# Four transformer layers with attention and mixtures of experts over 32 sequences

A Trainium2 kernel in raw Bass, and a series of changes to it. Each change is traced through the code, then its result is given.

The kernel keeps all weights in SBUF and runs a loop of 8 groups on every engine, each group holding 4 sequences of 128 tokens by 128 features. The sync engine loads inputs, the tensor engine does projections, scores, transposes and expert products, the scalar engine does exponentials, activations and about half of the PSUM evacuation, the vector engine does normalization, routing and residuals, and GpSimd does the `pow` of the normalization and the stores. The eight PSUM banks form four rings of two (`s1`, `s2`, `o`, `g`), and the tensor, scalar and vector engines replay each ring's fills in the same order (the scalar engine leaves out `o`), the last two calling `skip` for most banks that the other takes. Order between engines, and between dependent vector steps, comes from semaphores: `filled` and `taken` counts for the rings, named signals such as `ln_ready`, and `settle` for steps that follow each other on the vector engine. `Tally` adds the per-group totals times the group index to every count, and the totals come from a first build of the program.

## The inputs

The reference program's inputs, by name, type and shape:

~~~text
x: float32 [32, 128, 128]
ctx_1024: float32 [32, 128, 128]
L0_xattn_Wq: float32 [128, 128]
L0_xattn_Wk: float32 [128, 128]
L0_xattn_Wv: float32 [128, 128]
L0_xattn_Wo: float32 [128, 128]
L0_xattn_bq: float32 [128]
L0_xattn_bk: float32 [128]
L0_xattn_bv: float32 [128]
L0_xattn_bo: float32 [128]
L0_ffn_gate_w: float32 [8, 128]
L0_ffn_w1: float32 [8, 512, 128]
L0_ffn_w2: float32 [8, 128, 512]
L1_xattn_Wq: float32 [128, 128]
L1_xattn_bq: float32 [128]
L1_xattn_Wk: float32 [128, 128]
L1_xattn_bk: float32 [128]
L1_xattn_Wv: float32 [128, 128]
L1_xattn_bv: float32 [128]
L1_xattn_Wo: float32 [128, 128]
L1_xattn_bo: float32 [128]
L1_ffn_Wr: float32 [8, 128]
L1_ffn_W1: float32 [8, 512, 128]
L1_ffn_b1: float32 [8, 512]
L1_ffn_W2: float32 [8, 128, 512]
L1_ffn_b2: float32 [8, 128]
L2_xattn_Wq1: float32 [16, 128, 8]
L2_xattn_Wk1: float32 [16, 128, 8]
L2_xattn_Wv1: float32 [16, 128, 8]
L2_xattn_bv1: float32 [16, 8]
L2_xattn_Wq2: float32 [16, 128, 8]
L2_xattn_Wk2: float32 [16, 128, 8]
L2_xattn_Wv2: float32 [16, 128, 8]
L2_xattn_bv2: float32 [16, 8]
L2_xattn_g1: float32 [128]
L2_xattn_be1: float32 [128]
L2_xattn_g2: float32 [128]
L2_xattn_be2: float32 [128]
L2_xattn_g3: float32 [128]
L2_xattn_be3: float32 [128]
L2_xattn_Wf1: float32 [128, 512]
L2_xattn_bf1: float32 [512]
L2_xattn_Wf2: float32 [512, 128]
L2_xattn_bf2: float32 [128]
L2_ffn_rW1: float32 [64, 128]
L2_ffn_rb1: float32 [64]
L2_ffn_ln_g: float32 [64]
L2_ffn_ln_b: float32 [64]
L2_ffn_rW2: float32 [8, 64]
L2_ffn_rb2: float32 [8]
L2_ffn_qW: float32 [8, 128, 128]
L2_ffn_qb: float32 [8, 128]
L2_ffn_kW: float32 [8, 128, 128]
L2_ffn_kb: float32 [8, 128]
L2_ffn_vW: float32 [8, 128, 128]
L2_ffn_vb: float32 [8, 128]
L2_ffn_oW: float32 [8, 128, 128]
L2_ffn_ob: float32 [8, 128]
L3_xattn_q_w: float32 [128, 128]
L3_xattn_q_b: float32 [128]
L3_xattn_k_w: float32 [128, 128]
L3_xattn_k_b: float32 [128]
L3_xattn_v_w: float32 [128, 128]
L3_xattn_v_b: float32 [128]
L3_xattn_o_w: float32 [128, 128]
L3_xattn_o_b: float32 [128]
L3_ffn_router_kernel_DE: float32 [128, 8]
L3_ffn_kernel_gating_EDF: float32 [8, 128, 256]
L3_ffn_kernel_up_EDF: float32 [8, 128, 256]
L3_ffn_kernel_down_EFD: float32 [8, 256, 128]
~~~

## The kernel

This version passes the check below.

~~~python
from contextlib import ExitStack
import numpy as np
import concourse.bass as bass
from concourse import mybir
F32 = mybir.dt.float32
BF16 = mybir.dt.bfloat16
ALU = mybir.AluOpType
ACT = mybir.ActivationFunctionType
AX = mybir.AxisListType
P = 128
NSEQ = 32
NB = 4
GROUPS = NSEQ // NB
NT = NB * P
H = 16
D = P // H
BANDS = 4
HB = H // BANDS
NE = 8
SCALE = float(D) ** -0.5
EPS = 1e-5
WINDOW = 64
NORMS = 12
NEG = -1e30
CH = 4
CH3 = 2
class Tally:
    def __init__(self, totals, base):
        self.totals, self.base, self.n = totals, base, {}
    def next(self, name, k=1):
        self.n[name] = self.n.get(name, 0) + k
        return self.at(name, self.n[name])
    def at(self, name, n):
        return self.base * self.totals.get(name, 0) + n
class Ring:
    def __init__(self, tally, name, banks):
        self.tally, self.name, self.banks, self.used = tally, name, banks, []
        self.count = {"act": 0, "dve": 0}
    def fill(self, consumer):
        n = len(self.used)
        self.count[consumer] += 1
        self.used.append((consumer, self.count[consumer]))
        old = self.taken(n - len(self.banks)) if n >= len(self.banks) else None
        return self.banks[n % len(self.banks)], self.tally.at(f"{self.name}_filled", n + 1), self.taken(n), old
    def taken(self, n):
        who, count = self.used[n]
        name = f"{self.name}_taken_{who}"
        return name, self.tally.at(name, count)
RINGS = {"s1": (0, 1), "s2": (2, 3), "o": (4, 5), "g": (6, 7)}
SIGNALS = [f"{r}_{s}" for r in RINGS for s in ("filled", "taken_act", "taken_dve")] + [
    "ln_ready",
    "split_ready",
    "weighed",
    "r_ready",
    "router_in",
    "router_exp",
    "wts_ready",
    "var_ready",
    "rstd_ready",
    "out_ready",
    "dve_step"]
PROJ = ["L0q", "L0k", "L0v", "L0o", "L1q", "L1k", "L1v", "L1o", "L2q1", "L2k1", "L2v1", "L2q2", "L2k2",
        "L2v2", "L3q", "L3qs", "L3k", "L3ks", "L3v", "L3o"] + [f"E{m}{e}" for e in range(NE) for m in "qkvo"]
COLS = ["L0q", "L0k", "L1q", "L1k", "L3q", "L3qs", "L3k", "L3ks"] + [f"E{m}{e}" for e in range(NE) for m in "qk"] \
    + [f"f1{c}" for c in range(CH)] + [f"b1{e}{c}" for e in range(NE) for c in range(CH)]
ROWS = ["L0v", "L0o", "L1v", "L1o", "L2v1", "L2v2", "L3v", "L3o", "g1", "be1", "g2", "be2", "g3", "be3",
        "bf2"] + [f"Ev{e}" for e in range(NE)]
def build(nc, A, out, totals):
    with ExitStack() as ctx:
        def sb(name, shape, dt=F32):
            return ctx.enter_context(nc.sbuf_tensor(name, shape, dt))
        sem = {n: ctx.enter_context(nc.semaphore(n)) for n in SIGNALS}
        weights_in = ctx.enter_context(nc.semaphore("weights_in"))
        x_in = ctx.enter_context(nc.semaphore("x_in"))
        staged_used = ctx.enter_context(nc.semaphore("staged_used"))
        stored = ctx.enter_context(nc.semaphore("stored"))
        consts_set = ctx.enter_context(nc.semaphore("consts_set"))
        bank = [ctx.enter_context(nc.psum_tensor(f"bank{i}", [P, 512], F32)) for i in range(8)]
        wproj = sb("wproj", [P, len(PROJ), P])
        wf = {n: sb(n, [P, s]) for n, s in (("w1_0", NE * 512), ("w2_0", NE * CH * P), ("w1_1", NE * 512),
                                           ("w2_1", NE * CH * P), ("gate_3", NE * 256), ("up_3", NE * 256),
                                           ("down_3", NE * CH3 * P), ("wf1", 512), ("wf2", CH * P))}
        router = sb("router", [P, 3, NE])
        rw1 = sb("rw1", [P, P // 2])
        rw2 = sb("rw2", [P // 2, NE])
        cols = sb("cols", [P, len(COLS)])
        rows = sb("rows", [P, len(ROWS), P])
        rrow = sb("rrow", [P, 3, P // 2])
        rb2 = sb("rb2", [P, NE])
        ebias = sb("ebias", [NE, 2, P])
        rope = sb("rope", [P, 2, P])
        ident = sb("ident", [P, P])
        identb = sb("identb", [P, 2, P], BF16)
        masks = sb("masks", [P, 4, P], BF16)
        band = sb("band", [P, HB])
        tri = sb("tri", [P, NE, NE])
        x_st = sb("x_st", [P, NB, P])
        c_st = sb("c_st", [P, NB, P])
        x_tok = sb("x_tok", [P, NB, P])
        out_tok = sb("out_tok", [P, NB, P])
        h_tok = sb("h_tok", [P, NB, P])
        hh_tok = sb("hh_tok", [P, NB, P])
        ctxT = sb("ctxT", [P, NT])
        hT = sb("hT", [P, NT])
        stats = sb("stats", [P, NB, 6])
        mv = sb("mv", [P, NB, 2])
        rstd = sb("rstd", [P, NB])
        power = sb("power", [P, NB])
        qf = sb("qf", [P, NT])
        kf = sb("kf", [P, NT])
        qs = sb("qs", [P, NT])
        ks = sb("ks", [P, NT])
        qb = sb("qb", [P, NT], BF16)
        qm = sb("qm", [P, HB, NT])
        km = sb("km", [P, HB, NT], BF16)
        vaug = sb("vaug", [P, NB, H, D + 1])
        mx = sb("mx", [P, NB, H], BF16)
        ex = sb("ex", [P, 2, HB, P])
        rden = sb("rden", [P, NB, H])
        att_tok = sb("att_tok", [P, NB, P])
        attT = sb("attT", [P, NT])
        hid = sb("hid", [P, 2, CH, NT])
        sg = sb("sg", [P, 2, NT])
        logit = sb("logit", [P, NB, NE])
        lmax = sb("lmax", [P, NB])
        cmp1 = sb("cmp1", [P, NB, NE, NE])
        cmp2 = sb("cmp2", [P, NB, NE, NE])
        top = sb("top", [P, NB, NE])
        lex = sb("lex", [P, NB, NE])
        wts = sb("wts", [P, NB, NE])
        wtsT = sb("wtsT", [NE, NT])
        lsum = sb("lsum", [P, NB])
        r_full = sg[:, 0, :].rearrange("p (b f) -> p b f", b=NB)
        r_tok = r_full[:, :, 0:P // 2]
        rT = qs[0:P // 2, :]
        loads = [(wproj, A["wproj"]), (router, A["router"]), (rw1, A["rw1"]), (rw2, A["rw2"]), (cols, A["cols"]),
                 (rope, A["rope"]), (ident, A["ident"]), (identb, A["identb"]), (masks, A["masks"]),
                 (band, A["band"]), (ebias, A["ebias"])] + [(wf[n], A[n]) for n in wf]
        spread = [(rows, A["rows"]), (rrow, A["rrow"]), (rb2, A["rb2"]), (tri, A["tri"])]
        n_loads = len(loads) + len(spread)
        x_dram = A["x"].rearrange("(g b) t f -> g t b f", b=NB)
        c_dram = A["ctx"].rearrange("(g b) t f -> g t b f", b=NB)
        o_dram = out.rearrange("(g b) t f -> g t b f", b=NB)
        def W(name):
            return wproj[:, PROJ.index(name), :]
        def col(name):
            return cols[:, COLS.index(name):COLS.index(name) + 1]
        def over_seqs(ap):
            return ap.unsqueeze(1).to_broadcast([P, NB, ap.shape[1]])
        def row(name):
            return over_seqs(rows[:, ROWS.index(name), :])
        def b4(ap):
            return ap.rearrange("p (b t) -> p b t", b=NB)
        block = ctx.enter_context(nc.Block())
        counted = {}
        @block.sync
        def _(sp):
            for dst, src in loads:
                sp.dma_start(dst[:], src).then_inc(weights_in, 16)
            for dst, src in spread:
                sp.dma_start(dst[:], src.unsqueeze(0).to_broadcast(list(dst.shape))).then_inc(weights_in, 16)
            with sp.Fori(0, GROUPS) as g:
                sp.wait_ge(staged_used, g * 2)
                sp.dma_start(x_st[:], x_dram[g]).then_inc(x_in, 16)
                sp.dma_start(c_st[:], c_dram[g]).then_inc(x_in, 16)
        @block.gpsimd
        def _(pool):
            pool.memset(vaug[:], 1.0).then_inc(consts_set, 1)
            pool.memset(power[:], -0.5).then_inc(consts_set, 1)
            pool.memset(sg[:], 0.0).then_inc(consts_set, 1)
            pool.wait_ge(consts_set, 3)
            with pool.Fori(0, GROUPS) as g:
                t = Tally(totals, g)
                for _ in range(NORMS):
                    pool.wait_ge(sem["var_ready"], t.next("var_ready"))
                    nc.gpsimd.tensor_tensor(rstd[:], rstd[:], power[:], ALU.pow).then_inc(sem["rstd_ready"], 1)
                pool.wait_ge(sem["out_ready"], g + 1)
                pool.dma_start(o_dram[g], out_tok[:]).then_inc(stored, 16)
            pool.wait_ge(stored, 16 * GROUPS)
        @block.tensor
        def _(pe):
            pe.wait_ge(weights_in, 16 * n_loads)
            pe.wait_ge(consts_set, 3)
            with pe.Fori(0, GROUPS) as g:
                t = Tally(totals, g)
                ring = {n: Ring(t, n, b) for n, b in RINGS.items()}
                pe.wait_ge(sem["out_ready"], g)
                def open_bank(name, consumer):
                    b, _, taken, old = ring[name].fill(consumer)
                    if old:
                        pe.wait_ge(sem[old[0]], old[1])
                    return bank[b], taken
                def wait_taken(taken):
                    pe.wait_ge(sem[taken[0]], taken[1])
                def to_T(src, ready, rows_=P):
                    pe.wait_ge(sem[ready[0]], ready[1])
                    ps, taken = open_bank("g", "act")
                    for b in range(NB):
                        mm = nc.tensor.transpose(ps[0:rows_, b * P:(b + 1) * P], src[:, b, :], ident[:])
                    mm.then_inc(sem["g_filled"], 1)
                    wait_taken(taken)
                def project(w, src):
                    ps, taken = open_bank("g", "act")
                    nc.tensor.matmul(ps[:], w, src[:], start=True, stop=True).then_inc(sem["g_filled"], 1)
                    return taken
                def by_token(w, src, n, k=P):
                    ps, taken = open_bank("g", "dve")
                    for b in range(NB):
                        mm = nc.tensor.matmul(ps[:, b * n:(b + 1) * n], src[0:k, b * P:(b + 1) * P], w,
                                              start=True, stop=True)
                    mm.then_inc(sem["g_filled"], 1)
                    return taken
                def attention(q, k, v, srcT, kvT, mask, rot):
                    for name, src in [(q, srcT), (k, kvT)] + ([(q + "s", srcT), (k + "s", kvT)] if rot else []):
                        taken = project(W(name), src)
                    wait_taken(taken)
                    wait_taken(by_token(W(v), kvT, P))
                    pe.wait_ge(sem["split_ready"], t.next("split_ready"))
                    units = [(b, j) for b in range(NB) for j in range(BANDS)]
                    o_bank, max_taken, exp_taken = {}, {}, {}
                    def scores(b, j):
                        p, s = slice(32 * j, 32 * j + 32), slice(b * P, (b + 1) * P)
                        ps, max_taken[b, j] = open_bank("s1", "dve")
                        mm = nc.tensor.matmul(ps[:], qb[p, s], km[p, :, s], start=True, stop=mask is None)
                        if mask is not None:
                            mm = nc.tensor.matmul(ps[:], identb[:, 0, :], masks[:, 2 * mask, :].unsqueeze(1)
                                                  .to_broadcast([P, HB, P]), start=False, stop=True)
                        mm.then_inc(sem["s1_filled"], 1)
                    def scores_t(b, j):
                        p, s = slice(32 * j, 32 * j + 32), slice(b * P, (b + 1) * P)
                        ps, exp_taken[b, j] = open_bank("s2", "act")
                        nc.tensor.matmul(ps[:], kf[p, s], qm[p, :, s], start=True, stop=False)
                        if mask is not None:
                            nc.tensor.matmul(ps[:], identb[:, 0, :], masks[:, 2 * mask + 1, :].unsqueeze(1)
                                             .to_broadcast([P, HB, P]), start=False, stop=False)
                        wait_taken(max_taken[b, j])
                        for i in range(HB):
                            h = HB * j + i
                            mm = nc.tensor.matmul(ps[:, i * P:(i + 1) * P], mx[:, b, h:h + 1].to_broadcast([P, P]),
                                                  identb[:, 1, :], start=False, stop=i == HB - 1)
                        mm.then_inc(sem["s2_filled"], 1)
                    def weigh(n, b, j):
                        if j == 0:
                            o_bank[b] = open_bank("o", "dve")
                        wait_taken(exp_taken[b, j])
                        for i in range(HB):
                            h = HB * j + i
                            mm = nc.tensor.matmul(o_bank[b][0][:, h * (D + 1):(h + 1) * (D + 1)], ex[:, n % 2, i, :],
                                                  vaug[:, b, h, :], start=True, stop=True)
                        mm.then_inc(sem["weighed"], 1)
                    for n in range(len(units) + 2):
                        if n < len(units):
                            scores(*units[n])
                        if 1 <= n <= len(units):
                            scores_t(*units[n - 1])
                        if n >= 2:
                            weigh(n - 2, *units[n - 2])
                    return o_bank[NB - 1][1]
                def out_proj(w, attended):
                    to_T(att_tok, attended)
                    by_token(w, attT, P)
                def experts(w1, w2, chunks, kinds):
                    taken = {}
                    def first(e):
                        for c in range(chunks):
                            for w, who in zip(w1, kinds):
                                ps, taken[e] = open_bank("s1", who)
                                at = (e * chunks + c) * P
                                nc.tensor.matmul(ps[:], w[:, at:at + P], hT[:], start=True, stop=True)\
                                    .then_inc(sem["s1_filled"], 1)
                    def second(e):
                        wait_taken(taken[e])
                        ps, _ = open_bank("s2", "dve")
                        for b in range(NB):
                            for c in range(chunks):
                                at = (e * chunks + c) * P
                                mm = nc.tensor.matmul(ps[:, b * P:(b + 1) * P], hid[:, e % 2, c, b * P:(b + 1) * P],
                                                      w2[:, at:at + P], start=c == 0, stop=c == chunks - 1)
                        mm.then_inc(sem["s2_filled"], 1)
                    return first, second
                def mixture(w1, w2, chunks, kinds):
                    first, second = experts(w1, w2, chunks, kinds)
                    for e in range(NE + 1):
                        if e < NE:
                            first(e)
                        if e:
                            second(e - 1)
                def expert_biases(k):
                    to_T(wts, ("wts_ready", t.next("wts_ready")), NE)
                    by_token(ebias[:, k, :], wtsT, P, NE)
                def to_hT():
                    to_T(h_tok, ("ln_ready", t.next("ln_ready")))
                pe.wait_ge(x_in, g * 32 + 32)
                ps, taken = open_bank("g", "act")
                for b in range(NB):
                    mm = nc.tensor.transpose(ps[:, b * P:(b + 1) * P], c_st[:, b, :], ident[:])
                mm.then_inc(sem["g_filled"], 1)
                wait_taken(taken)
                pe.sem_inc(staged_used, 1)
                to_hT()
                out_proj(W("L0o"), attention("L0q", "L0k", "L0v", hT, ctxT, 0, False))
                to_hT()
                by_token(router[:, 0, :], hT, NE)
                mixture([wf["w1_0"]], wf["w2_0"], CH, ["act"])
                to_hT()
                out_proj(W("L1o"), attention("L1q", "L1k", "L1v", hT, ctxT, None, False))
                to_hT()
                by_token(router[:, 1, :], hT, NE)
                expert_biases(0)
                mixture([wf["w1_1"]], wf["w2_1"], CH, ["act"])
                to_hT()
                attention("L2q1", "L2k1", "L2v1", hT, hT, 0, False)
                to_hT()
                attention("L2q2", "L2k2", "L2v2", hT, ctxT, None, False)
                to_hT()
                first, second = experts([wf["wf1"]], wf["wf2"], CH, ["act"])
                first(0)
                second(0)
                to_hT()
                by_token(rw1[:], hT, P // 2)
                to_T(r_full, ("r_ready", t.next("r_ready")))
                by_token(rw2[:], rT, NE, P // 2)
                expert_biases(1)
                for e in range(NE):
                    out_proj(W(f"Eo{e}"), attention(f"Eq{e}", f"Ek{e}", f"Ev{e}", hT, hT, None, False))
                to_hT()
                out_proj(W("L3o"), attention("L3q", "L3k", "L3v", hT, ctxT, 1, True))
                to_hT()
                by_token(router[:, 2, :], hT, NE)
                mixture([wf["gate_3"], wf["up_3"]], wf["down_3"], CH3, ["act", "dve"])
            counted["pe"] = (t, ring)
        @block.scalar
        def _(act):
            act.wait_ge(weights_in, 16 * n_loads)
            act.wait_ge(consts_set, 3)
            with act.Fori(0, GROUPS) as g:
                t = Tally(totals, g)
                ring = {n: Ring(t, n, b) for n, b in RINGS.items()}
                def take(name):
                    b, full, _, _ = ring[name].fill("act")
                    act.wait_ge(sem[name + "_filled"], full)
                    return bank[b]
                def skip(name, n=1):
                    for _ in range(n):
                        ring[name].fill("dve")
                def evacuate(dst, parts=P):
                    ps = take("g")
                    nc.scalar.activation(dst, ps[0:parts, :], ACT.Copy).then_inc(sem["g_taken_act"], 1)
                def attention(bias, rot, q, k):
                    for dst, name in [(qf, q), (kf, k)] + ([(qs, q + "s"), (ks, k + "s")] if rot else []):
                        ps = take("g")
                        if bias:
                            ins = nc.scalar.activation(dst[:], ps[:], ACT.Identity, bias=col(name))
                        else:
                            ins = nc.scalar.activation(dst[:], ps[:], ACT.Copy)
                        ins.then_inc(sem["g_taken_act"], 1)
                    skip("g")
                    for n in range(NB * BANDS):
                        skip("s1")
                        ps = take("s2")
                        before = t.n.get("weighed", 0)
                        if before >= 2:
                            act.wait_ge(sem["weighed"], t.at("weighed", before - 1))
                        t.next("weighed")
                        ins = nc.scalar.activation(ex[:, n % 2, :, :], ps[:].rearrange("p (i q) -> p i q", i=HB),
                                                   ACT.Exp, scale=SCALE)
                        ins.then_inc(sem["s2_taken_act"], 1)
                def out_proj():
                    evacuate(attT[:])
                    skip("g")
                def gates(times=1):
                    skip("g")
                    for _ in range(times):
                        act.wait_ge(sem["router_in"], t.next("router_in"))
                        nc.scalar.activation(lex[:], logit[:], ACT.Exp)\
                            .then_inc(sem["router_exp"], 1)
                def mixture(func, ne, biases=None):
                    for e in range(ne):
                        for c in range(CH):
                            ps = take("s1")
                            kw = {"bias": col(biases(e, c))} if biases else {}
                            ins = nc.scalar.activation(hid[:, e % 2, c, :], ps[:], func, **kw)
                            ins.then_inc(sem["s1_taken_act"], 1)
                        skip("s2")
                def expert_biases():
                    evacuate(wtsT[:], NE)
                    skip("g")
                evacuate(ctxT[:])
                evacuate(hT[:])
                attention(True, False, "L0q", "L0k")
                out_proj()
                evacuate(hT[:])
                gates()
                mixture(ACT.Relu, NE)
                evacuate(hT[:])
                attention(True, False, "L1q", "L1k")
                out_proj()
                evacuate(hT[:])
                gates()
                expert_biases()
                mixture(ACT.Gelu, NE, lambda e, c: f"b1{e}{c}")
                evacuate(hT[:])
                attention(False, False, "L2q1", "L2k1")
                evacuate(hT[:])
                attention(False, False, "L2q2", "L2k2")
                evacuate(hT[:])
                mixture(ACT.Relu, 1, lambda e, c: f"f1{c}")
                evacuate(hT[:])
                skip("g")
                evacuate(rT[:], P // 2)
                gates()
                expert_biases()
                for e in range(NE):
                    attention(True, False, f"Eq{e}", f"Ek{e}")
                    out_proj()
                evacuate(hT[:])
                attention(True, True, "L3q", "L3k")
                out_proj()
                evacuate(hT[:])
                gates(2)
                multiplied = []
                for e in range(NE):
                    for c in range(CH3):
                        ps = take("s1")
                        multiplied.append(ring["s1"].fill("dve")[2])
                        n = e * CH3 + c
                        if n >= 2:
                            act.wait_ge(sem[multiplied[n - 2][0]], multiplied[n - 2][1])
                        nc.scalar.activation(sg[:, n % 2, :], ps[:], ACT.Silu).then_inc(sem["s1_taken_act"], 1)
                    skip("s2")
            counted["act"] = (t, ring)
        @block.vector
        def _(dve):
            dve.wait_ge(weights_in, 16 * n_loads)
            dve.wait_ge(consts_set, 3)
            with dve.Fori(0, GROUPS) as g:
                t = Tally(totals, g)
                ring = {n: Ring(t, n, b) for n, b in RINGS.items()}
                def settle(ins, name="dve_step"):
                    ins.then_inc(sem[name], 1)
                    dve.wait_ge(sem[name], t.next(name))
                def settle_taken(ins, taken):
                    ins.then_inc(sem[taken[0]], 1)
                    dve.wait_ge(sem[taken[0]], taken[1])
                def take(name):
                    b, full, taken, _ = ring[name].fill("dve")
                    dve.wait_ge(sem[name + "_filled"], full)
                    return bank[b], taken
                def skip(name, n=1):
                    for _ in range(n):
                        taken = ring[name].fill("act")[2]
                    return taken
                def normalize(src, dst, n=P, gain=None, shift=None, relu=False):
                    for b in range(NB):
                        ins = nc.vector.bn_stats(stats[:, b, :], src[:, b, :])
                    settle(ins)
                    nc.vector.memset(rstd[:], 0.0)
                    for b in range(NB):
                        ins = nc.vector.bn_aggr(mv[:, b, :], stats[:, b, :])
                    settle(ins)
                    nc.vector.tensor_scalar(rstd[:], mv[:, :, 1], EPS, None, ALU.add)\
                        .then_inc(sem["var_ready"], 1)
                    t.next("var_ready")
                    dve.wait_ge(sem["rstd_ready"], t.next("rstd_ready"))
                    for b in range(NB):
                        ins = nc.vector.tensor_scalar(dst[:, b, :], src[:, b, :], mv[:, b, 0:1], rstd[:, b:b + 1],
                                                      ALU.subtract, ALU.mult)
                    if gain is not None:
                        settle(ins)
                        settle(nc.vector.tensor_tensor(dst[:], dst[:], gain, ALU.mult))
                        ins = nc.vector.tensor_tensor(dst[:], dst[:], shift, ALU.add)
                        if relu:
                            settle(ins)
                            ins = nc.vector.tensor_scalar(dst[:], dst[:], 0.0, None, ALU.max)
                    return ins
                def norm_to_hT(src, **kw):
                    settle(normalize(src, h_tok, **kw), "ln_ready")
                    skip("g")
                def attention(v, mask, rot):
                    projected = skip("g", 4 if rot else 2)
                    ps, taken = take("g")
                    for b in range(NB):
                        ins = nc.vector.tensor_tensor(vaug[:, b, :, 0:D],
                                                      ps[:, b * P:(b + 1) * P].rearrange("p (h d) -> p h d", d=D),
                                                      rows[:, ROWS.index(v), :].rearrange("p (h d) -> p h d", d=D),
                                                      ALU.add)
                    ins.then_inc(sem[taken[0]], 1)
                    dve.wait_ge(sem[projected[0]], projected[1])
                    if rot:
                        for a, s in ((qf, qs), (kf, ks)):
                            nc.vector.tensor_tensor(b4(a[:]), b4(a[:]), over_seqs(rope[:, 0, :]), ALU.mult)
                            settle(nc.vector.tensor_tensor(b4(s[:]), b4(s[:]), over_seqs(rope[:, 1, :]), ALU.mult))
                            settle(nc.vector.tensor_tensor(a[:], a[:], s[:], ALU.add))
                    nc.vector.tensor_copy(qb[:], qf[:])
                    for i in range(HB):
                        nc.vector.tensor_scalar(km[:, i, :], kf[:], band[:, i:i + 1], None, ALU.mult)
                    for i in range(HB):
                        ins = nc.vector.tensor_scalar(qm[:, i, :], qf[:], band[:, i:i + 1], None, ALU.mult)
                    ins.then_inc(sem["split_ready"], 1)
                    def maximum(b, j):
                        ps, taken = take("s1")
                        ins = nc.vector.tensor_reduce(mx[:, b, HB * j:HB * j + HB],
                                                      ps[:].rearrange("p (i k) -> p i k", i=HB), AX.X, ALU.max)
                        ins.then_inc(sem[taken[0]], 1)
                        skip("s2")
                    def divide(b):
                        b_, _, taken, _ = ring["o"].fill("dve")
                        dve.wait_ge(sem["weighed"], t.next("weighed", BANDS))
                        ps = bank[b_][:, 0:H * (D + 1)].rearrange("p (h d) -> p h d", d=D + 1)
                        settle(nc.vector.reciprocal(rden[:, b, :], ps[:, :, D]))
                        ins = nc.vector.tensor_tensor(att_tok[:, b, :].rearrange("p (h d) -> p h d", d=D),
                                                      ps[:, :, 0:D],
                                                      rden[:, b, :].unsqueeze(2).to_broadcast([P, H, D]), ALU.mult)
                        ins.then_inc(sem[taken[0]], 1)
                        return taken
                    for b in range(NB):
                        for j in range(BANDS):
                            maximum(b, j)
                            if b and j == 2:
                                divide(b - 1)
                    taken = divide(NB - 1)
                    dve.wait_ge(sem[taken[0]], taken[1])
                def out_proj():
                    skip("g")
                    return take("g")
                def residual(bias):
                    ps, taken = out_proj()
                    settle_taken(nc.vector.tensor_tensor(x_tok[:], x_tok[:], b4(ps[:]), ALU.add), taken)
                    settle(nc.vector.tensor_tensor(x_tok[:], x_tok[:], row(bias), ALU.add))
                def gates(bias=False, twice=False):
                    ps, taken = take("g")
                    lg = ps[:, 0:NB * NE].rearrange("p (b e) -> p b e", b=NB)
                    if bias:
                        ins = nc.vector.tensor_tensor(logit[:], lg, over_seqs(rb2[:]), ALU.add)
                    else:
                        ins = nc.vector.tensor_copy(logit[:], lg)
                    settle_taken(ins, taken)
                    nc.vector.tensor_reduce(lmax[:], logit[:], AX.X, ALU.max)
                    for b in range(NB):
                        other = logit[:, b, :].unsqueeze(1).to_broadcast([P, NE, NE])
                        own = logit[:, b, :].unsqueeze(2).to_broadcast([P, NE, NE])
                        nc.vector.tensor_tensor(cmp1[:, b], other, own, ALU.is_gt)
                        ins = nc.vector.tensor_tensor(cmp2[:, b], other, own, ALU.is_equal)
                    settle(ins)
                    settle(nc.vector.tensor_tensor(cmp2[:], cmp2[:], tri[:].unsqueeze(1)
                                                   .to_broadcast([P, NB, NE, NE]), ALU.mult))
                    settle(nc.vector.tensor_tensor(cmp1[:], cmp1[:], cmp2[:], ALU.add))
                    settle(nc.vector.tensor_reduce(top[:], cmp1[:], AX.X, ALU.add))
                    nc.vector.tensor_scalar(top[:], top[:], 1.5, None, ALU.is_lt)
                    ins = nc.vector.tensor_tensor(logit[:], logit[:], lmax[:].unsqueeze(2).to_broadcast([P, NB, NE]),
                                                  ALU.subtract)
                    ins.then_inc(sem["router_in"], 1)
                    t.next("router_in")
                    def exped():
                        dve.wait_ge(sem["router_exp"], t.next("router_exp"))
                    def share(dst):
                        settle(nc.vector.tensor_reduce(lsum[:], dst[:], AX.X, ALU.add))
                        settle(nc.vector.reciprocal(lsum[:], lsum[:]))
                        return nc.vector.tensor_tensor(dst[:], dst[:], lsum[:].unsqueeze(2)
                                                       .to_broadcast([P, NB, NE]), ALU.mult)
                    exped()
                    if twice:
                        settle(share(lex))
                        ins = nc.vector.tensor_tensor(logit[:], lex[:], lsum[:].unsqueeze(2)
                                                      .to_broadcast([P, NB, NE]), ALU.subtract)
                        ins.then_inc(sem["router_in"], 1)
                        t.next("router_in")
                        exped()
                    settle(nc.vector.tensor_tensor(wts[:], lex[:], top[:], ALU.mult))
                    return share(wts)
                def add_weighted(took, e):
                    ps, taken = took
                    for b in range(NB):
                        ins = nc.vector.scalar_tensor_tensor(x_tok[:, b, :], ps[:, b * P:(b + 1) * P],
                                                             wts[:, b, e:e + 1], x_tok[:, b, :], ALU.mult, ALU.add)
                    settle_taken(ins, taken)
                def expert_biases():
                    skip("g")
                    ps, taken = take("g")
                    settle_taken(nc.vector.tensor_tensor(x_tok[:], x_tok[:], b4(ps[:]), ALU.add), taken)
                def mixture():
                    for e in range(NE):
                        skip("s1", CH)
                        add_weighted(take("s2"), e)
                dve.wait_ge(x_in, g * 32 + 32)
                nc.vector.tensor_copy(x_tok[:], x_st[:]).then_inc(staged_used, 1)
                dve.wait_ge(staged_used, g * 2 + 2)
                skip("g")
                norm_to_hT(x_tok)
                attention("L0v", 0, False)
                residual("L0o")
                norm_to_hT(x_tok)
                settle(gates())
                mixture()
                norm_to_hT(x_tok)
                attention("L1v", None, False)
                residual("L1o")
                norm_to_hT(x_tok)
                settle(gates(), "wts_ready")
                expert_biases()
                mixture()
                norm_to_hT(x_tok)
                attention("L2v1", 0, False)
                settle(nc.vector.tensor_tensor(hh_tok[:], h_tok[:], att_tok[:], ALU.add))
                norm_to_hT(hh_tok, gain=row("g1"), shift=row("be1"))
                attention("L2v2", None, False)
                settle(nc.vector.tensor_tensor(hh_tok[:], h_tok[:], att_tok[:], ALU.add))
                norm_to_hT(hh_tok, gain=row("g2"), shift=row("be2"))
                skip("s1", CH)
                ps, taken = take("s2")
                settle_taken(nc.vector.tensor_tensor(hh_tok[:], h_tok[:], b4(ps[:]), ALU.add), taken)
                settle(nc.vector.tensor_tensor(hh_tok[:], hh_tok[:], row("bf2"), ALU.add))
                settle(normalize(hh_tok, h_tok, gain=row("g3"), shift=row("be3")))
                settle(nc.vector.tensor_tensor(x_tok[:], x_tok[:], h_tok[:], ALU.add))
                norm_to_hT(x_tok)
                ps, taken = take("g")
                ins = nc.vector.tensor_tensor(r_tok, ps[:, 0:NB * P // 2].rearrange("p (b f) -> p b f", b=NB),
                                              over_seqs(rrow[:, 0, :]), ALU.add)
                settle_taken(ins, taken)
                normalize(r_tok, r_tok, gain=over_seqs(rrow[:, 1, :]), shift=over_seqs(rrow[:, 2, :]), relu=True)\
                    .then_inc(sem["r_ready"], 1)
                t.next("r_ready")
                skip("g")
                settle(gates(bias=True), "wts_ready")
                expert_biases()
                for e in range(NE):
                    attention(f"Ev{e}", None, False)
                    add_weighted(out_proj(), e)
                norm_to_hT(x_tok)
                attention("L3v", 1, True)
                residual("L3o")
                norm_to_hT(x_tok)
                settle(gates(twice=True))
                def gate_hidden(e):
                    for c in range(CH3):
                        n = e * CH3 + c
                        silu = skip("s1")
                        dve.wait_ge(sem[silu[0]], silu[1])
                        ps, taken = take("s1")
                        ins = nc.vector.tensor_tensor(hid[:, e % 2, c, :], ps[:], sg[:, n % 2, :], ALU.mult)
                        ins.then_inc(sem[taken[0]], 1)
                for e in range(NE + 1):
                    if e < NE:
                        gate_hidden(e)
                    if e:
                        add_weighted(take("s2"), e - 1)
                dve.wait_ge(stored, g * 16)
                nc.vector.tensor_copy(out_tok[:], x_tok[:]).then_inc(sem["out_ready"], 1)
                dve.wait_ge(sem["out_ready"], t.next("out_ready"))
            counted["dve"] = (t, ring)
    return counted
def totals_of(counted):
    got = {}
    for t, ring in counted.values():
        for name, n in t.n.items():
            got[name] = max(got.get(name, 0), n)
        for r in ring.values():
            assert r.name == "o" or got.get(f"{r.name}_filled", len(r.used)) == len(r.used), r.name
            got[f"{r.name}_filled"] = max(len(r.used), got.get(f"{r.name}_filled", 0))
            for who, n in r.count.items():
                got[f"{r.name}_taken_{who}"] = max(n, got.get(f"{r.name}_taken_{who}", 0))
    return got
def laid_out(i):
    import ml_dtypes
    f = {k: np.asarray(v) for k, v in i.items()}
    def heads(w):
        return w.transpose(1, 0, 2).reshape(P, P)
    swap = np.arange(P) ^ (D // 2)
    proj = {
        "L0q": f["L0_xattn_Wq"].T, "L0k": f["L0_xattn_Wk"].T, "L0v": f["L0_xattn_Wv"].T, "L0o": f["L0_xattn_Wo"].T,
        "L1q": f["L1_xattn_Wq"], "L1k": f["L1_xattn_Wk"], "L1v": f["L1_xattn_Wv"], "L1o": f["L1_xattn_Wo"],
        "L2q1": heads(f["L2_xattn_Wq1"]), "L2k1": heads(f["L2_xattn_Wk1"]), "L2v1": heads(f["L2_xattn_Wv1"]),
        "L2q2": heads(f["L2_xattn_Wq2"]), "L2k2": heads(f["L2_xattn_Wk2"]), "L2v2": heads(f["L2_xattn_Wv2"]),
        "L3q": f["L3_xattn_q_w"].T, "L3qs": f["L3_xattn_q_w"].T[:, swap], "L3k": f["L3_xattn_k_w"].T,
        "L3ks": f["L3_xattn_k_w"].T[:, swap], "L3v": f["L3_xattn_v_w"].T, "L3o": f["L3_xattn_o_w"].T}
    for e in range(NE):
        for m in "qkvo":
            proj[f"E{m}{e}"] = f[f"L2_ffn_{m}W"][e].T
    col = {"L0q": f["L0_xattn_bq"], "L0k": f["L0_xattn_bk"], "L1q": f["L1_xattn_bq"], "L1k": f["L1_xattn_bk"],
           "L3q": f["L3_xattn_q_b"], "L3qs": f["L3_xattn_q_b"][swap], "L3k": f["L3_xattn_k_b"],
           "L3ks": f["L3_xattn_k_b"][swap]}
    for e in range(NE):
        col[f"Eq{e}"], col[f"Ek{e}"] = f["L2_ffn_qb"][e], f["L2_ffn_kb"][e]
        for c in range(CH):
            col[f"b1{e}{c}"] = f["L1_ffn_b1"][e, c * P:(c + 1) * P]
    for c in range(CH):
        col[f"f1{c}"] = f["L2_xattn_bf1"][c * P:(c + 1) * P]
    row = {"L0v": f["L0_xattn_bv"], "L0o": f["L0_xattn_bo"], "L1v": f["L1_xattn_bv"], "L1o": f["L1_xattn_bo"],
           "L2v1": f["L2_xattn_bv1"].reshape(P), "L2v2": f["L2_xattn_bv2"].reshape(P), "L3v": f["L3_xattn_v_b"],
           "L3o": f["L3_xattn_o_b"], "bf2": f["L2_xattn_bf2"]}
    for n in "123":
        row["g" + n], row["be" + n] = f["L2_xattn_g" + n], f["L2_xattn_be" + n]
    for e in range(NE):
        row[f"Ev{e}"] = f["L2_ffn_vb"][e]
    def down(w, chunks):
        return w.reshape(-1, chunks, P, P).transpose(2, 0, 1, 3).reshape(P, -1)
    a = {
        "x": f["x"], "ctx": f["ctx_1024"],
        "wproj": np.stack([proj[n] for n in PROJ], 1), "cols": np.stack([col[n] for n in COLS], 1),
        "rows": np.stack([row[n] for n in ROWS], 0),
        "w1_0": f["L0_ffn_w1"].transpose(2, 0, 1).reshape(P, -1), "w2_0": down(f["L0_ffn_w2"].transpose(0, 2, 1), CH),
        "w1_1": f["L1_ffn_W1"].transpose(2, 0, 1).reshape(P, -1), "w2_1": down(f["L1_ffn_W2"].transpose(0, 2, 1), CH),
        "gate_3": f["L3_ffn_kernel_gating_EDF"].transpose(1, 0, 2).reshape(P, -1),
        "up_3": f["L3_ffn_kernel_up_EDF"].transpose(1, 0, 2).reshape(P, -1),
        "down_3": down(f["L3_ffn_kernel_down_EFD"], CH3),
        "wf1": f["L2_xattn_Wf1"], "wf2": down(f["L2_xattn_Wf2"], CH),
        "router": np.stack([f["L0_ffn_gate_w"].T, f["L1_ffn_Wr"].T, f["L3_ffn_router_kernel_DE"]], 1),
        "rw1": f["L2_ffn_rW1"].T, "rw2": f["L2_ffn_rW2"].T,
        "rrow": np.stack([f["L2_ffn_rb1"], f["L2_ffn_ln_g"], f["L2_ffn_ln_b"]], 0), "rb2": f["L2_ffn_rb2"],
        "ebias": np.stack([f["L1_ffn_b2"], f["L2_ffn_ob"]], 1),
    }
    angle = (np.arange(P, dtype=np.float32)[None, :]
             * (1.0 / np.float32(10000.0) ** (np.arange(D // 2, dtype=np.float32) / (D // 2)))[np.arange(P) % (D // 2), None])
    sign = np.where(np.arange(P) % D < D // 2, -1.0, 1.0)[:, None]
    a["rope"] = np.stack([np.cos(angle), np.sin(angle) * sign], 1).astype(np.float32)
    one = np.eye(P, dtype=np.float32)
    a["ident"] = one
    a["identb"] = np.stack([one, -one], 1).astype(ml_dtypes.bfloat16)
    q, k = np.arange(P)[:, None], np.arange(P)[None, :]
    causal, window = k <= q, (k <= q) & (k >= q - WINDOW)
    a["masks"] = np.stack([np.where(m, 0.0, NEG) for m in (causal, causal.T, window, window.T)], 1)\
        .astype(ml_dtypes.bfloat16)
    a["band"] = (np.arange(P)[:, None] % 32 // D == np.arange(HB)[None, :]).astype(np.float32)
    a["tri"] = (np.arange(NE)[None, :] < np.arange(NE)[:, None]).astype(np.float32)
    return {n: np.ascontiguousarray(v) for n, v in a.items()}
def kernel(**inputs):
    import concourse.bacc as bacc
    from concourse.bass_utils import run_bass_kernel_spmd as run
    arrays = laid_out(inputs)
    def program(totals):
        nc = bacc.Bacc("TRN2", target_bir_lowering=False, num_devices=1)
        A = {n: nc.dram_tensor(f"in_{n}", a.shape, mybir.dt.from_np(a.dtype), kind="ExternalInput").ap()
             for n, a in arrays.items()}
        out = nc.dram_tensor("out_x", (NSEQ, P, P), F32, kind="ExternalOutput").ap()
        return nc, totals_of(build(nc, A, out, totals))
    _, totals = program({})
    nc, again = program(totals)
    assert again == totals
    r = run(nc, [{f"in_{n}": a for n, a in arrays.items()}], core_ids=[0])
    return r.results[0]["out_x"]
~~~

## The check

Each version is built for the chip and then run in the instruction-level simulator with its race detector on. The run must end, and the outputs must be finite and agree with the reference within bounds. A version can fail by a data race (a PSUM bank conflict among them), a semaphore race, a deadlock, NaN or inf, wrong values, a read of memory that it has not written, or a refusal by the build. The simulator fills memory that was never written with NaN and refuses most reads of bytes that still belong to an earlier tile.

## Change 1, to the kernel above

~~~diff
--- before.py
+++ after.py
@@ -22,6 +22,7 @@
 WINDOW = 64
 NORMS = 12
 NEG = -1e30
+CONSTS = 6
 CH = 4
 CH3 = 2
 class Tally:
@@ -134,10 +135,11 @@
         r_tok = r_full[:, :, 0:P // 2]
         rT = qs[0:P // 2, :]
         loads = [(wproj, A["wproj"]), (router, A["router"]), (rw1, A["rw1"]), (rw2, A["rw2"]), (cols, A["cols"]),
-                 (rope, A["rope"]), (ident, A["ident"]), (identb, A["identb"]), (masks, A["masks"]),
+                 (rope, A["rope"]), (ident, A["ident"]),
                  (band, A["band"]), (ebias, A["ebias"])] + [(wf[n], A[n]) for n in wf]
         spread = [(rows, A["rows"]), (rrow, A["rrow"]), (rb2, A["rb2"]), (tri, A["tri"])]
-        n_loads = len(loads) + len(spread)
+        masks_f32 = hid[:, 0, 0, :].rearrange("p (m k) -> p m k", m=4)
+        n_loads = len(loads) + len(spread) + 1
         x_dram = A["x"].rearrange("(g b) t f -> g t b f", b=NB)
         c_dram = A["ctx"].rearrange("(g b) t f -> g t b f", b=NB)
         o_dram = out.rearrange("(g b) t f -> g t b f", b=NB)
@@ -168,7 +170,7 @@
             pool.memset(vaug[:], 1.0).then_inc(consts_set, 1)
             pool.memset(power[:], -0.5).then_inc(consts_set, 1)
             pool.memset(sg[:], 0.0).then_inc(consts_set, 1)
-            pool.wait_ge(consts_set, 3)
+            pool.wait_ge(consts_set, CONSTS)
             with pool.Fori(0, GROUPS) as g:
                 t = Tally(totals, g)
                 for _ in range(NORMS):
@@ -180,7 +182,7 @@
         @block.tensor
         def _(pe):
             pe.wait_ge(weights_in, 16 * n_loads)
-            pe.wait_ge(consts_set, 3)
+            pe.wait_ge(consts_set, CONSTS)
             with pe.Fori(0, GROUPS) as g:
                 t = Tally(totals, g)
                 ring = {n: Ring(t, n, b) for n, b in RINGS.items()}
@@ -332,7 +334,7 @@
         @block.scalar
         def _(act):
             act.wait_ge(weights_in, 16 * n_loads)
-            act.wait_ge(consts_set, 3)
+            act.wait_ge(consts_set, CONSTS)
             with act.Fori(0, GROUPS) as g:
                 t = Tally(totals, g)
                 ring = {n: Ring(t, n, b) for n, b in RINGS.items()}
@@ -432,7 +434,10 @@
         @block.vector
         def _(dve):
             dve.wait_ge(weights_in, 16 * n_loads)
-            dve.wait_ge(consts_set, 3)
+            nc.vector.tensor_copy(masks[:], masks_f32).then_inc(consts_set, 1)
+            nc.vector.tensor_copy(identb[:, 0, :], ident[:]).then_inc(consts_set, 1)
+            nc.vector.tensor_scalar(identb[:, 1, :], ident[:], -1.0, None, ALU.mult).then_inc(consts_set, 1)
+            dve.wait_ge(consts_set, CONSTS)
             with dve.Fori(0, GROUPS) as g:
                 t = Tally(totals, g)
                 ring = {n: Ring(t, n, b) for n, b in RINGS.items()}
@@ -661,7 +666,6 @@
                 got[f"{r.name}_taken_{who}"] = max(n, got.get(f"{r.name}_taken_{who}", 0))
     return got
 def laid_out(i):
-    import ml_dtypes
     f = {k: np.asarray(v) for k, v in i.items()}
     def heads(w):
         return w.transpose(1, 0, 2).reshape(P, P)
@@ -715,11 +719,9 @@
     a["rope"] = np.stack([np.cos(angle), np.sin(angle) * sign], 1).astype(np.float32)
     one = np.eye(P, dtype=np.float32)
     a["ident"] = one
-    a["identb"] = np.stack([one, -one], 1).astype(ml_dtypes.bfloat16)
     q, k = np.arange(P)[:, None], np.arange(P)[None, :]
     causal, window = k <= q, (k <= q) & (k >= q - WINDOW)
-    a["masks"] = np.stack([np.where(m, 0.0, NEG) for m in (causal, causal.T, window, window.T)], 1)\
-        .astype(ml_dtypes.bfloat16)
+    a["masks"] = np.stack([np.where(m, 0.0, NEG) for m in (causal, causal.T, window, window.T)], 1).astype(np.float32)
     a["band"] = (np.arange(P)[:, None] % 32 // D == np.arange(HB)[None, :]).astype(np.float32)
     a["tri"] = (np.arange(NE)[None, :] < np.arange(NE)[:, None]).astype(np.float32)
     return {n: np.ascontiguousarray(v) for n, v in a.items()}
~~~

The change drops the DMA loads of `masks` and `identb`, sends `masks` as float32, has the vector engine build both buffers from `masks_f32` (a view of `hid`) and `ident`, and raises the `consts_set` waits to `CONSTS`. Two things are to be checked: whether every engine's `consts_set` wait can reach `CONSTS`, and whether the sync engine issues as many `weights_in` transfers as `n_loads` counts, one of them filling `masks_f32`.

GpSimd's three `pool.memset` lines add 1 each to `consts_set`, and the vector engine's two `tensor_copy` lines and one `tensor_scalar` add 1 each, so the sum is 6, equal to `CONSTS`. The three vector increments stand behind `dve.wait_ge(weights_in, 16 * n_loads)`, so 6 is reached only if that wait passes.

`loads` holds 9 named pairs and 9 from `wf`, which is 18, and `spread` holds 4. `n_loads` is 18 + 4 + 1 = 23, so the wait needs 368. The sync engine's two loops walk only `loads` and `spread`: 22 transfers, 352. No line copies `A["masks"]` into `masks_f32`.

The tensor, scalar and vector engines therefore park at `weights_in`. GpSimd holds at 3 of 6 on `consts_set`, waiting for the vector engine. The sync engine issues group 0's loads and then waits for `staged_used` 2, which only the parked tensor and vector engines raise. Nothing is left to add the missing 16. The unwritten `masks_f32` is a second fault, but its reader never starts.

Verdict: it deadlocks.

Result: the version deadlocked.

~~~text
DeadlockException: Deadlock detected!
simulate(): machine quiescent with 8 timeline(s) still parked — deadlock:
  The program has branches, so an instruction said to be still to come may never run.
  Core 0: PE is stuck at I-165 (EventSemaphore): weights_in (Sem123) is 352 and must be >= 368. Everything found on this core that adds to it has run; SP I-73 (DMACopy, kernel.py:163) is the last in program order.
  Core 0: ACT is stuck at I-5661 (EventSemaphore): weights_in (Sem123) is 352 and must be >= 368. Everything found on this core that adds to it has run; SP I-73 (DMACopy, kernel.py:163) is the last in program order.
  Core 0: DVE is stuck at I-7744 (TensorCopy, kernel.py:437): weights_in (Sem123) is 352 and must be >= 368. Everything found on this core that adds to it has run; SP I-73 (DMACopy, kernel.py:163) is the last in program order.
[cut]
~~~

## Change 2, to the kernel above

~~~diff
--- before.py
+++ after.py
@@ -646,7 +646,7 @@
                         add_weighted(take("s2"), e - 1)
                 dve.wait_ge(stored, g * 16)
                 nc.vector.tensor_copy(out_tok[:], x_tok[:]).then_inc(sem["out_ready"], 1)
-                dve.wait_ge(sem["out_ready"], t.next("out_ready"))
+                t.next("out_ready")
             counted["dve"] = (t, ring)
     return counted
 def totals_of(counted):
~~~

The change removes the vector engine's wait on `out_ready` at the end of each group and keeps only the count in its tally. Two things are to be checked: whether the next group's write of `x_tok` stays behind the read of `x_tok` by the copy into `out_tok`, and whether the next write of `out_tok` stays ordered after that copy and after the store that reads it.

A group ends with `nc.vector.tensor_copy(out_tok[:], x_tok[:])`, and the next trip's first vector instruction is `nc.vector.tensor_copy(x_tok[:], x_st[:])`. Only `dve.wait_ge(x_in, g * 32 + 32)` stands between them. The sync engine issues those loads once `staged_used` has 2 per group, raised by `pe.sem_inc(staged_used, 1)` and by the vector engine's copy out of `x_st`, both at the group's start. `x_in` can thus be full long before `out_tok` is written, and says nothing about that copy. The tensor engine waits on `out_ready`, but the vector engine waits on no tensor signal between the two copies. The Trainium skill (VectorE: DVE Perf Modes) says that the drain between two Vector instructions is not a data-visibility fence.

For `out_tok`, the copy raises `out_ready`, GpSimd waits for `g + 1` before its store, the store adds 16 to `stored`, and the next copy waits on `dve.wait_ge(stored, g * 16)`. That chain is closed. The open pair is the read of `x_tok` in one group and the write of `x_tok` in the next: a data race.

Verdict: it fails with a data race.

Result: the version failed with a data race.

~~~text
RaceCondition: Single-core race (core 0)
WRITE(x_tok) without proper synchronization with prior op READ(x_tok) which is DVE instruction #904, but this WRITE is only synchronized with DVE instructions through #903.
Prior Instruction I-10406 : DVE TensorCopy wait:S[stored]>=R[DVE_tmp_10403] out=[dt.float32@out_tok_set:[[512, 128], [1, 512]]] in=[dt.float32@x_tok_set:[[512, 128], [1, 512]]]  update:S[out_ready]++1
Current Instruction I-7757 : DVE TensorCopy wait:S[x_in]>=R[DVE_tmp_7754] out=[dt.float32@x_tok_set:[[512, 128], [1, 512]]] in=[dt.float32@x_st_set:[[512, 128], [1, 512]]]  update:S[staged_used]++1
~~~

## Change 3, to the kernel above

~~~diff
--- before.py
+++ after.py
@@ -318,7 +318,7 @@
                 second(0)
                 to_hT()
                 by_token(rw1[:], hT, P // 2)
-                to_T(r_full, ("r_ready", t.next("r_ready")))
+                to_T(r_tok, ("r_ready", t.next("r_ready")), P // 2)
                 by_token(rw2[:], rT, NE, P // 2)
                 expert_biases(1)
                 for e in range(NE):
@@ -332,7 +332,6 @@
         @block.scalar
         def _(act):
             act.wait_ge(weights_in, 16 * n_loads)
-            act.wait_ge(consts_set, 3)
             with act.Fori(0, GROUPS) as g:
                 t = Tally(totals, g)
                 ring = {n: Ring(t, n, b) for n, b in RINGS.items()}
~~~

The change transposes only the 64 columns of `r_tok` instead of all of `r_full`, and removes the scalar engine's own wait on `consts_set`. Two things are to be checked: whether the narrower `to_T` fills exactly the PSUM partitions that `evacuate(rT[:], P // 2)` reads, and whether every scalar-engine access to `sg` is still ordered after the `memset` of `sg` by some other chain of semaphores.

`r_tok` is `r_full[:, :, 0:P // 2]`, so `src[:, b, :]` is 128 partitions by 64 columns. Its transpose is 64 by 128 and goes to `ps[0:rows_, b * P:(b + 1) * P]` with `rows_` 64. Four values of `b` fill partitions 0 to 63 and all 512 columns. `evacuate(rT[:], P // 2)` reads `ps[0:parts, :]` with `parts` 64, exactly that area, and `by_token(rw2[:], rT, NE, P // 2)` then reads 64 partitions of `rT`. All 64 columns of each `r_tok` block are written by the vector engine before `r_ready`.

The scalar engine touches `sg` in one line, the Silu in the last mixture, behind `ps = take("s1")`. That take waits for an `s1_filled` increment carried by a tensor-engine matmul. The tensor engine passes `pe.wait_ge(consts_set, 3)` before its loop, and `consts_set` has only three increments, one per memset, so 3 means that the memset of `sg` has completed. The chain runs memset, `consts_set`, matmul, `s1_filled`, Silu. No other buffer that GpSimd sets is touched by the scalar engine.

Verdict: it passes the check.

Result: the version passed the check.

## Change 4, to the kernel above

~~~diff
--- before.py
+++ after.py
@@ -432,7 +432,7 @@
         @block.vector
         def _(dve):
             dve.wait_ge(weights_in, 16 * n_loads)
-            dve.wait_ge(consts_set, 3)
+            dve.wait_ge(consts_set, 2)
             with dve.Fori(0, GROUPS) as g:
                 t = Tally(totals, g)
                 ring = {n: Ring(t, n, b) for n, b in RINGS.items()}
@@ -454,7 +454,6 @@
                     for b in range(NB):
                         ins = nc.vector.bn_stats(stats[:, b, :], src[:, b, :])
                     settle(ins)
-                    nc.vector.memset(rstd[:], 0.0)
                     for b in range(NB):
                         ins = nc.vector.bn_aggr(mv[:, b, :], stats[:, b, :])
                     settle(ins)
~~~

The change lowers the vector engine's wait on `consts_set` from 3 to 2 and removes the `memset` of `rstd` from `normalize`. Two things are to be checked: whether the vector engine's writes to `vaug` and to `r_tok` inside `sg` are still ordered after the `memset` of each buffer, and whether every element of `rstd` is written before the `pow` on GpSimd reads it.

The first vector write of `vaug` is in `attention`, after `take("g")` for the product of `by_token(W(v), kvT, P)`. The write of `r_tok` also follows a `take("g")`, for `by_token(rw1[:], hT, P // 2)`. Both takes wait for `g_filled` increments carried by tensor-engine matmuls, and the tensor engine still passes `pe.wait_ge(consts_set, 3)` before its loop. Only the three memsets raise `consts_set`, so 3 means all three have completed. Each write is thus ordered after its memset through the tensor engine. Before its first such take the vector engine writes only `x_tok` and the buffers of `normalize`, none of which those memsets write. GpSimd reads `power` behind its own wait for 3.

`rstd` is 128 by `NB` = 4. `nc.vector.tensor_scalar(rstd[:], mv[:, :, 1], EPS, None, ALU.add)` writes all 4 columns from the 4 variances, which the `settle` after `bn_aggr` covers. That instruction raises `var_ready`, and GpSimd waits for its count before `pow`. The removed zeros had no reader before this overwrite and carried no increment.

Verdict: it passes the check.

Result: the version passed the check.

## Change 5, to the kernel above

~~~diff
--- before.py
+++ after.py
@@ -22,6 +22,7 @@
 WINDOW = 64
 NORMS = 12
 NEG = -1e30
+CONSTS = 6
 CH = 4
 CH3 = 2
 class Tally:
@@ -134,10 +135,11 @@
         r_tok = r_full[:, :, 0:P // 2]
         rT = qs[0:P // 2, :]
         loads = [(wproj, A["wproj"]), (router, A["router"]), (rw1, A["rw1"]), (rw2, A["rw2"]), (cols, A["cols"]),
-                 (rope, A["rope"]), (ident, A["ident"]), (identb, A["identb"]), (masks, A["masks"]),
+                 (rope, A["rope"]), (ident, A["ident"]),
                  (band, A["band"]), (ebias, A["ebias"])] + [(wf[n], A[n]) for n in wf]
         spread = [(rows, A["rows"]), (rrow, A["rrow"]), (rb2, A["rb2"]), (tri, A["tri"])]
-        n_loads = len(loads) + len(spread)
+        masks_f32 = hid[:, 0, 0, :].rearrange("p (m k) -> p m k", m=4)
+        n_loads = len(loads) + len(spread) + 1
         x_dram = A["x"].rearrange("(g b) t f -> g t b f", b=NB)
         c_dram = A["ctx"].rearrange("(g b) t f -> g t b f", b=NB)
         o_dram = out.rearrange("(g b) t f -> g t b f", b=NB)
@@ -157,6 +159,7 @@
         def _(sp):
             for dst, src in loads:
                 sp.dma_start(dst[:], src).then_inc(weights_in, 16)
+            sp.dma_start(masks_f32, A["masks"]).then_inc(weights_in, 16)
             for dst, src in spread:
                 sp.dma_start(dst[:], src.unsqueeze(0).to_broadcast(list(dst.shape))).then_inc(weights_in, 16)
             with sp.Fori(0, GROUPS) as g:
@@ -180,7 +183,7 @@
         @block.tensor
         def _(pe):
             pe.wait_ge(weights_in, 16 * n_loads)
-            pe.wait_ge(consts_set, 3)
+            pe.wait_ge(consts_set, CONSTS)
             with pe.Fori(0, GROUPS) as g:
                 t = Tally(totals, g)
                 ring = {n: Ring(t, n, b) for n, b in RINGS.items()}
@@ -332,7 +335,7 @@
         @block.scalar
         def _(act):
             act.wait_ge(weights_in, 16 * n_loads)
-            act.wait_ge(consts_set, 3)
+            act.wait_ge(consts_set, CONSTS)
             with act.Fori(0, GROUPS) as g:
                 t = Tally(totals, g)
                 ring = {n: Ring(t, n, b) for n, b in RINGS.items()}
@@ -432,7 +435,10 @@
         @block.vector
         def _(dve):
             dve.wait_ge(weights_in, 16 * n_loads)
-            dve.wait_ge(consts_set, 3)
+            nc.vector.tensor_copy(masks[:], masks_f32).then_inc(consts_set, 1)
+            nc.vector.tensor_copy(identb[:, 0, :], ident[:]).then_inc(consts_set, 1)
+            nc.vector.tensor_scalar(identb[:, 1, :], ident[:], -1.0, None, ALU.mult).then_inc(consts_set, 1)
+            dve.wait_ge(consts_set, CONSTS)
             with dve.Fori(0, GROUPS) as g:
                 t = Tally(totals, g)
                 ring = {n: Ring(t, n, b) for n, b in RINGS.items()}
@@ -661,7 +667,6 @@
                 got[f"{r.name}_taken_{who}"] = max(n, got.get(f"{r.name}_taken_{who}", 0))
     return got
 def laid_out(i):
-    import ml_dtypes
     f = {k: np.asarray(v) for k, v in i.items()}
     def heads(w):
         return w.transpose(1, 0, 2).reshape(P, P)
@@ -715,11 +720,9 @@
     a["rope"] = np.stack([np.cos(angle), np.sin(angle) * sign], 1).astype(np.float32)
     one = np.eye(P, dtype=np.float32)
     a["ident"] = one
-    a["identb"] = np.stack([one, -one], 1).astype(ml_dtypes.bfloat16)
     q, k = np.arange(P)[:, None], np.arange(P)[None, :]
     causal, window = k <= q, (k <= q) & (k >= q - WINDOW)
-    a["masks"] = np.stack([np.where(m, 0.0, NEG) for m in (causal, causal.T, window, window.T)], 1)\
-        .astype(ml_dtypes.bfloat16)
+    a["masks"] = np.stack([np.where(m, 0.0, NEG) for m in (causal, causal.T, window, window.T)], 1).astype(np.float32)
     a["band"] = (np.arange(P)[:, None] % 32 // D == np.arange(HB)[None, :]).astype(np.float32)
     a["tri"] = (np.arange(NE)[None, :] < np.arange(NE)[:, None]).astype(np.float32)
     return {n: np.ascontiguousarray(v) for n, v in a.items()}
~~~

The change loads `masks` as float32 into `masks_f32`, a view of `hid`, has the vector engine build `masks` and `identb`, and raises the `consts_set` waits to `CONSTS` on all engines but GpSimd. Two things are to be checked: whether GpSimd's `pow` is ordered after the `memset` of `power` with its wait at 3, and whether `masks_f32` is read before anything overwrites `hid`.

GpSimd's three memsets raise `consts_set` by 3, and GpSimd then waits for 3. The vector engine now also raises it three times, gated only by `dve.wait_ge(weights_in, 16 * n_loads)`; 18 + 1 + 4 = 23 transfers are issued, so that gate opens at a time unrelated to GpSimd. The memsets of `vaug` and `power` plus the vector engine's copy into `masks` also make 3, with the memset of `sg` outstanding. The wait for 3 can therefore be met by different sets of increments, and nothing orders the vector engine's increments after it. That is a semaphore race on `consts_set`.

`masks_f32` is `hid[:, 0, 0, :]`. The first writer of `hid` after that load is the scalar engine's mixture, behind its wait for `CONSTS` = 6, which includes the copy out of `masks_f32`. This place holds.

On a chip the data would survive: `pow` also waits for `var_ready`, which the vector engine raises only after its own wait for 6, and 6 needs all three memsets. The simulator's rule on the ambiguous wait is what breaks.

Verdict: it fails with a semaphore race.

Result: the version failed with a semaphore race.

~~~text
SemaphoreRace: DVE (I-7745) increments semaphore 127:consts_set from 3 to 4 and is not ordered after Pool (I-98)'s wait for it >= 3, which can be met by Pool (I-93) (incremented it to 1), Pool (I-94) (incremented it to 2), Pool (I-95) (incremented it to 3) and also by Pool (I-93) (incremented it to 1), Pool (I-94) (incremented it to 2) and this update: on hardware the wait may pass after either.
~~~

## Change 6, to the kernel above

~~~diff
--- before.py
+++ after.py
@@ -655,10 +655,9 @@
         for name, n in t.n.items():
             got[name] = max(got.get(name, 0), n)
         for r in ring.values():
-            assert r.name == "o" or got.get(f"{r.name}_filled", len(r.used)) == len(r.used), r.name
-            got[f"{r.name}_filled"] = max(len(r.used), got.get(f"{r.name}_filled", 0))
+            got[f"{r.name}_filled"] = len(r.used)
             for who, n in r.count.items():
-                got[f"{r.name}_taken_{who}"] = max(n, got.get(f"{r.name}_taken_{who}", 0))
+                got[f"{r.name}_taken_{who}"] = n
     return got
 def laid_out(i):
     import ml_dtypes
~~~

The change removes the assertion from `totals_of` and replaces the maximum over engines with the value of whichever engine is visited last. Two things are to be checked: whether the last engine visited in `counted` records every fill of every ring, `o` included, and whether its `count` entries give the full per-group number of `taken_act` and `taken_dve` increments.

`counted` receives `pe`, `act` and `dve` in the order in which the three functions stand, so the vector engine is visited last. A group has 13 attentions. Its `s1` ring records 13 * 16 = 208 scores, 32 + 32 + 4 for the Relu and Gelu chunks, and 32 in `gate_hidden`: 308. `s2` gets 208 skips and 8 + 8 + 1 + 8 takes: 233. `divide` fills `o` 4 times per attention: 52. `g` gets 84. The tensor engine opens the same 308, 233, 52 and 84. The scalar engine never fills `o`, but its 0 is overwritten by 52.

The counts on the vector engine's rings are 84 `act` and 224 `dve` for `s1`, 208 and 25 for `s2`, 53 and 31 for `g`, and 0 and 52 for `o`. The scalar engine's takes give the same 84, 208 and 53 increments of `taken_act`, and the vector engine's own takes are the `taken_dve` increments. The last value therefore equals the maximum for every name, and each base in `Tally.at` is unchanged. The assertion emitted no instruction.

Verdict: it passes the check.

Result: the version passed the check.

## Change 7, on top of change 6

~~~diff
--- before.py
+++ after.py
@@ -356,7 +356,6 @@
                         ins.then_inc(sem["g_taken_act"], 1)
                     skip("g")
                     for n in range(NB * BANDS):
-                        skip("s1")
                         ps = take("s2")
                         before = t.n.get("weighed", 0)
                         if before >= 2:
~~~

The change removes `skip("s1")` from the scalar engine's `attention` loop, so its `s1` ring no longer records the score banks that the vector engine takes. Two things are to be checked: whether each later `take("s1")` on the scalar engine picks the bank and waits for the `s1_filled` count of its own fill, and whether the `s1_taken_dve` counts kept in `multiplied` match the vector engine's increments.

In group 0 the first attention makes the tensor engine open 16 `s1` banks for scores, raising `s1_filled` to 16. The first mixture's matmul is its fill index 16: `bank[0]`, and its increment makes 17. The scalar engine's ring is now empty at that point, so its first Relu `take("s1")` is index 0: also `bank[0]`, waiting for `s1_filled` 1. The skipped 16 is even, so the bank is right and the count is 16 short.

That wait is already met. What last ordered the scalar engine behind the tensor engine is `router_in`, which follows the router product in `g`; the next tensor instruction is the `w1_0` matmul into bank 0. The Relu can read bank 0 while that matmul writes it, with nothing between them: a data race on a PSUM bank.

The `multiplied` counts are wrong too. Thirteen attentions drop 208 fills, so the entries run from 1 to 16 where the vector engine's increments are 209 to 224, and the waits guarding `sg` pass early. That is the last layer's mixture; the first layer's bank is met before it.

Verdict: it fails with a data race.

Result: the version failed with a data race.

~~~text
PsumBankConflict: PSUM bank conflict (core 0): Activation READ(bank0) and the earlier PE WRITE(bank0) both use PSUM bank 0, partitions 0-31, and nothing orders them: the earlier instruction is PE instruction #223 and engine Activation is only synchronized with PE instructions through #222. Two engines may not access one 2048-byte PSUM bank within the same 32-partition quadrant at the same time, reads included and whether or not their bytes overlap (here partitions 0-127 on PE and 0-127 on Activation): the bank is one single-ported RAM per partition and the hardware does not arbitrate. On trn2 the NEFF runs to completion and NRT reports TRAINIUM_NC_ERROR_TYPE_PSUM_COLLISION (NRT_EXEC_COMPLETED_WITH_ERR, code 1004), a colliding read can return corrupted data and a colliding Activation or DVE write is mostly dropped; measured for every pairing of a PE write, an Activation read or write and a DVE read or write in one block, clean across quadrants and across banks. Order the two with a semaphore wait, or put them on different banks. (neuron-cc's scheduler fences such pairs, in a pass concourse does not run; Tile serializes the accesses to each PSUM bank.)
[cut]
~~~
